# Four conditioned transformer layers with split-precision attention over eight sequences

A Trainium2 kernel in raw Bass, and a series of changes to it. Each change is traced through the code, then its result is given.

The kernel runs 32 steps, one per layer and sequence, through `run_steps`; each engine has its own instruction stream, and counted semaphores order the streams. In a step `score` forms query-by-key scores in `s_bank`, `score_max` takes the negated row maximum into `neg_max`, and `max_turn`, `max_copy` and `max_rows` carry it as two extra rows into `q_stack`. `score_t` then forms key-by-query scores that already include this shift in `st_bank`, `exps` applies the exponential into `probs`, and `values` multiplies by `v_aug`, whose columns of 1.0 give the row sums. Layer 1 is causal: triangular masks `mask_q` and `mask_k`, built on GpSimd at the start, enter the maximum and the shifted scores. Projections, the MLP of the previous step and the inputs of the next steps are interleaved with this work.

## The inputs

The reference program's inputs, by name, type and shape:

~~~text
x: float32 [8, 256, 256]
cond_1024: float32 [8, 256]
L0_cond_W_ada: float32 [256, 1536]
L0_cond_b_ada: float32 [1536]
L0_cond_Wq: float32 [256, 256]
L0_cond_bq: float32 [256]
L0_cond_Wk: float32 [256, 256]
L0_cond_bk: float32 [256]
L0_cond_Wv: float32 [256, 256]
L0_cond_bv: float32 [256]
L0_cond_Wo: float32 [256, 256]
L0_cond_bo: float32 [256]
L0_cond_W1: float32 [256, 1024]
L0_cond_b1: float32 [1024]
L0_cond_W2: float32 [1024, 256]
L0_cond_b2: float32 [256]
L1_cond_Wqkv: float32 [256, 768]
L1_cond_Wproj: float32 [256, 256]
L1_cond_bproj: float32 [256]
L1_cond_W1: float32 [256, 1024]
L1_cond_b1: float32 [1024]
L1_cond_W2: float32 [1024, 256]
L1_cond_b2: float32 [256]
L1_cond_g1: float32 [256]
L1_cond_be1: float32 [256]
L1_cond_g2: float32 [256]
L1_cond_be2: float32 [256]
L1_cond_Wada: float32 [256, 1536]
L1_cond_bada: float32 [1536]
L2_cond_ln_g: float32 [256]
L2_cond_ln_b: float32 [256]
L2_cond_Wg: float32 [256, 256]
L2_cond_bg: float32 [256]
L2_cond_Wb: float32 [256, 256]
L2_cond_bb: float32 [256]
L2_cond_Wqkv: float32 [768, 256]
L2_cond_bqkv: float32 [768]
L2_cond_Wp: float32 [256, 256]
L2_cond_bp: float32 [256]
L2_cond_W1: float32 [1024, 256]
L2_cond_b1: float32 [1024]
L2_cond_W2: float32 [256, 1024]
L2_cond_b2: float32 [256]
L3_cond_Wqkv: float32 [256, 768]
L3_cond_bqkv: float32 [768]
L3_cond_Wproj: float32 [256, 256]
L3_cond_bproj: float32 [256]
L3_cond_W1: float32 [256, 1024]
L3_cond_b1: float32 [1024]
L3_cond_W2: float32 [1024, 256]
L3_cond_b2: float32 [256]
L3_cond_Wt: float32 [256, 1536]
L3_cond_bt: float32 [1536]
L3_cond_g1: float32 [256]
L3_cond_be1: float32 [256]
L3_cond_g2: float32 [256]
L3_cond_be2: float32 [256]
~~~

## The kernel

This version passes the check below. Parts that the changes do not touch are left out, as marked.

~~~python
from contextlib import ExitStack
import numpy as np
import concourse.bass as bass
from concourse import mybir
P = 128
B, N, D, H, FF = 8, 256, 256, 16, 1024
HD = D // H
T = N // P
KT = D // P
FT = FF // P
PAIRS = H // 2
LAYERS = 4
STEPS = LAYERS * B
HAS_MLP = (True, True, False, True)
CAUSAL = (False, True, False, False)
QKV_BIAS = (True, False, True, True)
SCORE_SCALE = (HD ** -0.5, HD ** -0.5, 1.0, HD ** -0.5)
MOD_STEP = (0, B, 2 * B + 1)
EPS = 1e-5
MASKED = -1e30
KB = 3 * 2 * HD
KM = KB + 2
# ... lines 23 to 25 left out
ALU = mybir.AluOpType
ACT = mybir.ActivationFunctionType
AX = mybir.AxisListType
VECS = {}
# ... lines 30 to 37 left out
NVEC = sum(c for _, c in VECS.values())
O_QKV, O_O = 0, KT * 3 * D
O_1 = O_O + KT * D
O_2 = O_1 + KT * FF
WCOLS = O_2 + FT * D
ADA = 6 * D
NROW = 5
NPAR = 4
class Step:
    def __init__(self, off, reg=None):
        self.off, self.reg = off, reg
        self.layer, self.par = off // B, off % 2
    def back(self, n):
        return Step(self.off - n, self.reg)
    def ahead(self, n):
        return Step(self.off + n, self.reg)
    @property
    def exists(self):
        return self.reg is not None or 0 <= self.off < STEPS
    @property
    def seq(self):
        b = self.off % B
        return b if self.reg is None else self.reg + b
    @property
    def wrapped_seq(self):
        return self.seq if self.reg is None else (self.reg + self.off % B) % B
    def _value(self, first, per, c):
        value = first * per + c
        if self.reg is None:
# ... lines 67 to 69 left out
    def count(self, per, c):
        return self._value(self.off, per, c)
    def mlp(self, per, c):
        return self._value(self.off - (B if self.layer > 2 else 0), per, c)
def cond_seq_blocks(nc, x, cond_t, vecs, rows, ada, weights, out):
    par_dram = nc.dram_tensor("par_dram", (LAYERS, B, NPAR, D), F32).ap()
    qk_dram = nc.dram_tensor("qk_dram", (2, 4, KT, P, N), F32).ap()
    with ExitStack() as ctx:
        def sb(name, shape, dt=F32):
            return ctx.enter_context(nc.sbuf_tensor(name, shape, dt))
        def sb_at(name, shape, offset):
            return nc.alloc_sbuf_tensor_at(name, shape, F32, offset=offset)
        def sem(name):
            return ctx.enter_context(nc.semaphore(name))
# ... lines 84 to 102 left out
        par_sb = [sb(f"par_sb{i}", [P, NPAR, D]) for i in range(2)]
        q_stack = [sb(f"q_stack{i}", [P, H, N]) for i in range(2)]
        k_stack = [sb(f"k_stack{i}", [P, PAIRS, N]) for i in range(2)]
        v_aug = [sb(f"v_aug{i}", [P, T, H, 2 * HD]) for i in range(2)]
        xn1 = sb("xn1", [P, T, D])
        ht1 = sb("ht1", [P, KT, N])
        ht2 = sb("ht2", [P, KT, N])
        q_hi, q_lo, k_hi, k_lo = (sb(n, [P, KT, N]) for n in ("q_hi", "q_lo", "k_hi", "k_lo"))
        neg_max = sb("neg_max", [P, T, H])
        max_parts = sb("max_parts", [P, 2, T, 2, H // 2])
        max_t = [sb(f"max_t{i}", [H, N]) for i in range(2)]
# ... lines 114 to 119 left out
        hid = sb("hid", [P, FT, N])
        xg = [sb(f"xg{i}", [P, T, D]) for i in range(2)]
        ht2_raw = xn2
        x1 = xg[0]
        prod = sb("prod", [P, T, D])
        row_t = prod[0:B]
        stats = sb("stats", [P, 2, T, 6])
        mv = sb("mv", [P, 2, T, 2])
        veps = sb("veps", [P, 2, T])
        rstd = sb("rstd", [P, 2, T])
        eps_c = sb("eps_c", [P, T])
        half_c = sb("half_c", [P, T])
        table_out = sb("table_out", [P, 1])
        ident = sb("ident", [P, P])
        ident_b = sb("ident_b", [P, P], BF16)
        mask_q = sb("mask_q", [P, T * P])
        mask_k = sb("mask_k", [P, 2, P], BF16)
        dense = [ctx.enter_context(nc.psum_tensor(f"dense{i}", [P, 512], F32)) for i in range(2)]
        s_bank = [ctx.enter_context(nc.psum_tensor(f"s_bank{i}", [P, 512], F32)) for i in range(2)]
        st_bank = [ctx.enter_context(nc.psum_tensor(f"st_bank{i}", [P, 512], F32)) for i in range(2)]
        o_bank = [ctx.enter_context(nc.psum_tensor(f"o_bank{i}", [P, 512], F32)) for i in range(2)]
        cond_ld, vec_ld, row_ld, ada_first_ld, ada_ld = (
            sem(n) for n in ("cond_ld", "vec_ld", "row_ld", "ada_first_ld", "ada_ld"))
        wqkv_ld = [sem(f"wqkv_ld{l}") for l in range(LAYERS)]
        w_ld = [sem(f"w_ld{l}") for l in range(LAYERS)]
        w2_ld = [sem(f"w2_ld{l}") for l in range(LAYERS)]
        x_ld = [sem(f"x_ld{i}") for i in range(3)]
        consts, cleared, q_filled, kv_filled = sem("consts"), sem("cleared"), sem("q_filled"), sem("kv_filled")
        mod_cols = sem("mod_cols")
        w1_hi_sb, w1_split = sem("w1_hi_sb"), sem("w1_split")
        silu_exp, silu_chain, silu_done = sem("silu_exp"), sem("silu_chain"), sem("silu_done")
        mod_ps, mod_chain, mod_done, par_st = sem("mod_ps"), sem("mod_chain"), sem("mod_done"), sem("par_st")
        par_ld = sem("par_ld")
        ln1_stats, ln1_mv, ln1_veps, ln1_rstd, xn1_done = (
            sem(n) for n in ("ln1_stats", "ln1_mv", "ln1_veps", "ln1_rstd", "xn1_done"))
        ln2_stats, ln2_mv, ln2_veps, ln2_rstd, xn2_done = (
            sem(n) for n in ("ln2_stats", "ln2_mv", "ln2_veps", "ln2_rstd", "xn2_done"))
        ht1_ps, ht1_sb, q_ps, k_ps, v_ps = (sem(n) for n in ("ht1_ps", "ht1_sb", "q_ps", "k_ps", "v_ps"))
        q_hi_sb, q_lo_sb, k_hi_sb, k_lo_sb, v_sb = (
            sem(n) for n in ("q_hi_sb", "q_lo_sb", "k_hi_sb", "k_lo_sb", "v_sb"))
        q_spill, k_spill, stack_ld = sem("q_spill"), sem("k_spill"), sem("stack_ld")
        s_ps, s_max, max_hi, max_lo, max_ps, max_sb, max_ld = (
            sem(n) for n in ("s_ps", "s_max", "max_hi", "max_lo", "max_ps", "max_sb", "max_ld"))
        st_ps, p_sb, o_ps, o_copy, ot_ps, rec_sb, ao_sb = (
            sem(n) for n in ("st_ps", "p_sb", "o_ps", "o_copy", "ot_ps", "rec_sb", "ao_sb"))
        aot_ps, aot_sb, proj_ps, prod1, xg1, x1_done = (
            sem(n) for n in ("aot_ps", "aot_sb", "proj_ps", "prod1", "xg1", "x1_done"))
        mod1_now, mod2_now = sem("mod1_now"), sem("mod2_now")
        ht2_ps, ht2_raw_sb, ht2_hi_sb, ht2_sb, w1_ps, gelu_sb, w2_ps, prod2, xg2, x2_done = (
            sem(n) for n in ("ht2_ps", "ht2_raw_sb", "ht2_hi_sb", "ht2_sb", "w1_ps", "gelu_sb", "w2_ps", "prod2", "xg2", "x2_done"))
        out_st = sem("out_st")
        def col(l, name, i):
            c = VECS[l, name][0] + i
            return vec[:, c:c + 1]
        def w_qkv(l, kt, c0, c1):
            return w_sb[l % 2][:, O_QKV + kt * 3 * D + c0:O_QKV + kt * 3 * D + c1]
        def w_o(l, kt):
            return w_sb[l % 2][:, O_O + kt * D:O_O + (kt + 1) * D]
        def w_1(l, parts, kt, j):
            return parts[l % 2][:, kt, j * P:(j + 1) * P].bitcast(F32R)
        def w_2(l, j):
            return w_sb[l % 2][:, O_2 + j * D:O_2 + (j + 1) * D]
        def wait(eng, s, value):
            if not isinstance(value, int) or value > 0:
                eng.wait_ge(s, value)
        def inputs_of(a):
            return a.exists and (a.reg is not None or a.off > 1)
        def modulation_of(g):
            return MOD_STEP.index(g.off) + 1 if g.reg is None and g.off in MOD_STEP else None
        def modulations_before(g):
            return 1 + sum(m < g.off for m in MOD_STEP)
        def run_steps(eng, step, after=None):
            def single(g):
                step(g)
                if after:
                    after(g)
            for l in range(LAYERS):
                first = B - 1 if CAUSAL[l] else 3
                for b in range(first):
                    single(Step(l * B + b))
                if CAUSAL[l]:
                    single(Step(l * B + B - 1))
                    continue
                with eng.Fori(0, B - 1 - first, 2) as r:
                    r = nc.s_assert_within(r, 0, B - 3 - first, skip_runtime_bounds_check_because="the loop's last value")
                    step(Step(l * B + first, r))
                    step(Step(l * B + first + 1, r))
                single(Step(l * B + B - 1))
        def max_rows(eng, g, half):
            wait(eng, max_sb, g.count(2, half + 1))
            h0 = half * H // 2
            for part in range(2):
                dst = q_stack[g.par][KB + part:KB + part + 1, h0:h0 + H // 2, :]
                src = max_t[half][part * H // 2:(part + 1) * H // 2, :]
                eng.dma_start(dst, src).then_inc(max_ld, 16)
        def cols_bank(l, norm):
            return s_bank[norm] if l == 0 else dense[0]
        def split3(ap):
            return ap.rearrange("p (a n) -> p a n", a=2)
        block = ctx.enter_context(nc.Block())
        @block.sync
        def _(sp):
            def load_weights(l, c0, c1, loaded):
                sp.dma_start(w_sb[l % 2][:, c0:c1], weights[l][:, c0:c1]).then_inc(loaded[l], 16)
# ... lines 224 to 235 left out
            def store_rows(l):
                sp.wait_ge(mod_done, l + 1)
                sp.dma_start(par_dram[l], row_out[:]).then_inc(par_st, 16)
# ... lines 239 to 249 left out
            def rows_of(a, part):
                return qk_dram[a.par, part].rearrange("t (j r) n -> r (t j) n", j=4)
            def stack(a):
# ... lines 253 to 260 left out
                for quad, part in enumerate((2, 3, 2)):
                    sp.dma_start(k_stack[a.par][quad:quad + KB - 2:3], rows_of(a, part)).then_inc(stack_ld, 16)
            def step(g):
                a, c, done = g.ahead(1), g.back(1), g.back(2)
                mlp = c.exists and HAS_MLP[c.layer]
                if inputs_of(a):
                    spill(a)
                    stack(a)
                if g.reg is None:
                    wait(sp, x2_done, done.count(1, 1))
                sp.wait_ge(par_st, 16 * (g.layer + 1))
                src = par_dram[g.layer].rearrange("b r d -> b (r d)")[bass.ds(g.seq, 1) if g.reg is not None else slice(g.seq, g.seq + 1)]
                sp.dma_start(par_sb[g.par][:].rearrange("p r d -> p (r d)"),
                             src.rearrange("b n -> (b n)").partition_broadcast(P)).then_inc(par_ld, 16)
                if done.exists and done.layer == LAYERS - 1:
                    store(done)
                if mlp:
                    max_rows(sp, g, 1)
                if a.exists and HAS_MLP[g.layer]:
                    max_rows(sp, a, 0)
            def store(c):
# ... lines 282 to 287 left out
            def after(g):
                l, last_layer = g.layer, g.layer == LAYERS - 1
                if g.off == l * B:
                    wait(sp, x2_done, g.back(1).count(1, 1))
                    if HAS_MLP[l] and l > 0:
                        load_weights(l, O_2, WCOLS, w2_ld)
                    if not last_layer:
                        load_weights(l + 1, 0, O_O, wqkv_ld)
                if modulation_of(g):
                    store_rows(modulation_of(g))
                    next_modulation(modulation_of(g) + 1)
                if g.off == l * B + B - 1 and not last_layer:
                    load_weights(l + 1, O_O, O_2 if HAS_MLP[l + 1] else O_1, w_ld)
            spill(Step(0))
            sp.wait_ge(q_filled, 2)
            sp.wait_ge(kv_filled, 4)
            stack(Step(0))
            store_rows(0)
            spill(Step(1))
            sp.wait_ge(stack_ld, 144)
            stack(Step(1))
            sp.wait_ge(max_ld, 32)
            next_modulation(1)
            run_steps(sp, step, after)
            for i in (Step(STEPS - 2), Step(STEPS - 1)):
                sp.wait_ge(x2_done, i.count(1, 1))
                store(i)
            sp.wait_ge(out_st, 16 * B)
        @block.gpsimd
        def _(pool):
            nc.gpsimd.memset(ident[:], 0.0).then_inc(cleared, 1)
            nc.gpsimd.memset(ident_b[:], 0.0).then_inc(cleared, 1)
            nc.gpsimd.memset(mask_q[:], 0.0).then_inc(cleared, 1)
            nc.gpsimd.memset(mask_k[:], 0.0).then_inc(cleared, 1)
            nc.gpsimd.memset(eps_c[:], EPS).then_inc(consts, 1)
            nc.gpsimd.memset(half_c[:], -0.5).then_inc(consts, 1)
            pool.wait_ge(cleared, 4)
            for m in (ident, ident_b):
                nc.gpsimd.affine_select(out=m[:], in_=m[:], compare_op=ALU.not_equal, fill=1.0, base=0,
                                        pattern=[[-1, P]], channel_multiplier=1).then_inc(consts, 1)
            m = mask_q[:, P:2 * P]
            nc.gpsimd.affine_select(out=m, in_=m, compare_op=ALU.is_ge, fill=MASKED, base=0,
                                    pattern=[[-1, P]], channel_multiplier=1).then_inc(consts, 1)
            nc.gpsimd.affine_select(out=mask_k[:], in_=mask_k[:], compare_op=ALU.is_ge, fill=MASKED, base=0,
                                    pattern=[[0, 2], [1, P]], channel_multiplier=-1).then_inc(consts, 1)
            pool.wait_ge(consts, 2)
            def fill_stack(i):
                nc.gpsimd.memset(q_stack[i][:], 0.0).then_inc(q_filled, 1)
            def power(i, which, mv_s, veps_s, rstd_s):
                wait(pool, mv_s, i.count(1, 1))
                nc.gpsimd.tensor_tensor(veps[:, which, :], mv[:, which, :, 1], eps_c[:], ALU.add).then_inc(veps_s, 1)
                wait(pool, veps_s, i.count(1, 1))
                nc.gpsimd.tensor_tensor(rstd[:, which, :], veps[:, which, :], half_c[:], ALU.pow).then_inc(rstd_s, 1)
            def addend(c, which, s):
                if which:
                    src = x1[:]
                else:
                    src = (x_sb[:, bass.ds(c.seq, 1)] if c.reg is not None else x_sb[:, c.seq:c.seq + 1])[:, 0]
                row = 2 * which + 1
                nc.gpsimd.tensor_tensor(xg[which][:], src, par_sb[c.par][:, row:row + 1, :].to_broadcast([P, T, D]),
                                        ALU.add).then_inc(s, 1)
            def pick(i, norm, s):
                m = mod[:, i.layer, norm]
                src = m[:, :, :, bass.ds(i.seq, 1)] if i.reg is not None else m[:, :, :, i.seq:i.seq + 1]
                nc.gpsimd.tensor_copy(mod_now[:, norm], src).then_inc(s, 1)
            def split_w1(l):
                before = l - (l > 2)
                pool.wait_ge(w_ld[l], 16)
                if before:
                    pool.wait_ge(w2_ps, before * B)
                for i in range(FT // 2):
                    cols = slice(2 * i * P, 2 * (i + 1) * P)
                    raw = w_sb[l % 2][:, O_1:O_2].rearrange("p (k f) -> p k f", k=KT)[:, :, cols]
                    hi, lo = w1_hi[l % 2][:, :, cols], w1_lo[l % 2][:, :, cols]
                    nc.gpsimd.tensor_copy(hi.bitcast(F32R), raw).then_inc(w1_hi_sb, 1)
                    pool.wait_ge(w1_hi_sb, before * FT // 2 + i + 1)
                    nc.gpsimd.tensor_tensor(lo.bitcast(F32R), raw, hi, ALU.subtract).then_inc(w1_split, 1)
            def step(g):
                c, a, n = g.back(1), g.ahead(1), g.ahead(2)
                if inputs_of(a):
                    pool.wait_ge(mod_cols, 2 * (a.layer + 1))
                    if g.reg is None:
                        wait(pool, ht1_sb, a.count(1, 0))
                    pick(a, 0, mod1_now)
                if c.exists:
                    power(c, 1, ln2_mv, ln2_veps, ln2_rstd)
                    if c.layer != 2:
                        pick(c, 1, mod2_now)
                    addend(c, 1, xg2)
                    if g.reg is None and g.off % B == 1 and g.layer > 0 and HAS_MLP[g.layer]:
                        split_w1(g.layer)
                wait(pool, par_ld, g.count(16, 16))
                if n.exists:
                    power(n, 0, ln1_mv, ln1_veps, ln1_rstd)
                else:
                    wait(pool, xg2, c.count(1, 1))
                    wait(pool, xn2_done, c.count(1, 1))
                addend(g, 0, xg1)
            power(Step(0), 0, ln1_mv, ln1_veps, ln1_rstd)
            pool.wait_ge(mod_cols, 1)
            pick(Step(0), 0, mod1_now)
            power(Step(1), 0, ln1_mv, ln1_veps, ln1_rstd)
            pool.wait_ge(ht1_sb, 1)
            pick(Step(1), 0, mod1_now)
            fill_stack(0)
# ... lines 393 to 400 left out
        def _(act):
            act.wait_ge(cond_ld, 16)
            nc.scalar.activation(silu_t[:], cond_sb[:], ACT.Exp, scale=-1.0).then_inc(silu_exp, 1)
            def hi_part(a, which, ps, bank, dst, done, spilled):
                wait(act, spilled, a.count(32, 0))
                wait(act, ps, a.count(1, 1))
# ... lines 407 to 414 left out
            def query_hi(a):
                hi_part(a, "bq", q_ps, 0, q_hi, q_hi_sb, q_spill)
            def key_hi(a):
                hi_part(a, "bk", k_ps, 1, k_hi, k_hi_sb, k_spill)
            def value_copy(a):
# ... lines 420 to 423 left out
                src = o_bank[1][:].rearrange("p (t h d) -> p t h d", t=T, h=H)
                nc.scalar.activation(v_aug[a.par][:, :, :, 0:HD], src, ACT.Copy).then_inc(v_sb, 1)
            def modulate(i, norm, bank, ready, v, dst, done):
                wait(act, ready, v)
                src = split3(bank[:])
# ... lines 429 to 432 left out
            def modulate1(a):
                wait(act, v_ps, a.count(1, 0))
                wait(act, mod1_now, a.count(1, 1))
                modulate(a, 0, o_bank[1], ht1_ps, a.count(1, 1), ht1, ht1_sb)
            def modulate2(c):
                wait(act, mod2_now, c.mlp(1, 1))
                modulate(c, 1, dense[0], ht2_ps, c.mlp(1, 1), ht2_raw, ht2_raw_sb)
# ... lines 440 to 453 left out
            def bring_table(func):
                nc.scalar.activation(table_out[:], eps_c[:, 0:1], func)
# ... lines 456 to 465 left out
            def exps(g, *pairs):
                l = g.layer
                for p in pairs:
                    if p % 2 == 0:
                        wait(act, o_ps, g.count(4, p // 2 - 1) if p >= 4 else g.count(4, p // 2 + 3 - 4))
                    for kt in range(T):
                        wait(act, st_ps, g.count(16, 2 * p + kt + 1))
                        q0 = P if CAUSAL[l] and kt else 0
                        src = split3(st_bank[kt][:])[:, :, q0:N]
                        nc.scalar.activation(probs[p % 4][:, kt, :, q0:N], src, ACT.Exp,
                                             scale=SCORE_SCALE[l]).then_inc(p_sb, 1)
            def step(g):
                c, a = g.back(1), g.ahead(1)
                inputs, mlp = inputs_of(a), c.exists and HAS_MLP[c.layer]
                if inputs:
                    modulate1(a)
                if mlp:
                    exps(g, 0)
                    if inputs:
                        query_hi(a)
                    exps(g, 1)
                    if inputs:
                        key_hi(a)
                else:
                    max_rows(act, g, 0)
                    if inputs:
                        query_hi(a)
                        key_hi(a)
                    exps(g, 0, 1)
                exps(g, 2, 3)
                if mlp:
                    modulate2(c)
                if inputs:
                    value_copy(a)
                if mlp:
                    bring_table(ACT.Gelu)
                    gelus(c)
                    bring_table(ACT.Exp)
                else:
                    max_rows(act, g, 1)
                exps(g, 4, 5, 6, 7)
                ao_transposed(g)
            act.wait_ge(consts, 1)
            act.wait_ge(vec_ld, 16)
            nc.scalar.activation(bv_scaled[:], vec[:, VECS[2, "bv"][0]:VECS[2, "bv"][0] + KT], ACT.Copy,
                                 scale=D ** -0.5).then_inc(silu_exp, 1)
            act.wait_ge(silu_exp, 2)
            for first in (Step(0), Step(1)):
# ... lines 514 to 521 left out
        def _(dve):
            def fill_stack(i):
                nc.vector.memset(k_stack[i][:], 1.0).then_inc(kv_filled, 1)
                nc.vector.memset(v_aug[i][:], 1.0).then_inc(kv_filled, 1)
            fill_stack(0)
            dve.wait_ge(silu_exp, 1)
            nc.vector.tensor_scalar(silu_t[:], silu_t[:], 1.0, None, ALU.add).then_inc(silu_chain, 1)
            dve.wait_ge(silu_chain, 1)
            nc.vector.reciprocal(silu_t[:], silu_t[:]).then_inc(silu_chain, 1)
# ... lines 531 to 533 left out
            def link(ins):
                chained[0] += 1
                ins.then_inc(mod_chain, 1)
                dve.wait_ge(mod_chain, chained[0])
            def modulation_cols(l, norms=(0, 1)):
                dve.wait_ge(vec_ld, 16)
                dve.wait_ge(mod_ps, 3 * l + 1 + norms[-1])
                cols = cols_bank(l, norms[0])[:, 0:64].rearrange("p (c b) -> p c b", b=B)
                tt, stt = nc.vector.tensor_tensor, nc.vector.scalar_tensor_tensor
                n0, n1 = norms[0], norms[-1] + 1
                if l == 2:
                    def vec_of(name):
                        c = VECS[l, name][0]
                        return vec[:, c:c + KT].unsqueeze(2).to_broadcast([P, KT, B])
                    fac, add = mod[:, l, 0, 0], mod[:, l, 0, 1]
                    tt(mod_t[:, 0], cols[:, 0:KT], vec_of("bg"), ALU.add)
                    link(tt(mod_t[:, 1], cols[:, KT:2 * KT], vec_of("bb"), ALU.add))
                    tt(fac, mod_t[:, 0], vec_of("lg"), ALU.mult)
                    link(tt(add, mod_t[:, 0], vec_of("lb"), ALU.mult))
                    ins = tt(add, add, mod_t[:, 1], ALU.add)
                else:
                    def vec_of(name, per_norm, i):
                        c = VECS[l, name][0]
                        v = vec[:, c:c + 2 * per_norm * KT].rearrange("p (n s t) -> p n s t", n=2, s=per_norm)
                        return v[:, n0:n1, i].unsqueeze(3).to_broadcast([P, n1 - n0, KT, B])
                    shift, scale = (cols.rearrange("p (n s t) b -> p n s t b", n=2, s=2)[:, n0:n1, i] for i in range(2))
                    fac, add = (mod[:, l, n0:n1, i] for i in range(2))
                    def scale_plus_one():
                        for n in range(n1 - n0):
                            ins = stt(fac[:, n], scale[:, n], 1.0, vec_of("ada", 3, 1)[:, n], ALU.add, ALU.add)
                        return ins
                    if l == 0:
                        scale_plus_one()
                        ins = tt(add, shift, vec_of("ada", 3, 0), ALU.add)
                    else:
                        tt(mod_t[:, n0:n1], shift, vec_of("ada", 3, 0), ALU.add)
                        link(scale_plus_one())
                        link(tt(add, fac, vec_of("g1", 2, 1), ALU.mult))
                        tt(fac, fac, vec_of("g1", 2, 0), ALU.mult)
                        ins = tt(add, add, mod_t[:, n0:n1], ALU.add)
                ins.then_inc(mod_cols, len(norms))
                dve.wait_ge(mod_cols, 2 * l + 1 + norms[-1])
            def modulation_rows(l):
# ... lines 577 to 583 left out
                if l == 2:
                    link(nc.vector.tensor_tensor(row_t[:, 0], r[:, 0], row_in[:, 0], ALU.add))
                    nc.vector.tensor_tensor(row_out[:, 2], row_t[:, 0], row_in[:, 1], ALU.mult)
                    nc.vector.tensor_copy(row_out[:, 0], row_in[:, 4])
                    nc.vector.tensor_copy(row_out[:, 1], row_in[:, 4])
                    link(nc.vector.tensor_tensor(row_t[:, 1], r[:, 1], row_in[:, 2], ALU.add))
                    link(nc.vector.tensor_tensor(row_t[:, 0], row_t[:, 0], row_in[:, 3], ALU.mult))
                    nc.vector.tensor_tensor(row_out[:, 3], row_t[:, 0], row_t[:, 1], ALU.add).then_inc(mod_done, 1)
                else:
                    link(nc.vector.tensor_tensor(row_out[:, 0], r[:, 0], row_in[:, 0], ALU.add))
                    link(nc.vector.tensor_tensor(row_out[:, 2], r[:, 1], row_in[:, 2], ALU.add))
                    nc.vector.tensor_tensor(row_out[:, 1], row_out[:, 0], row_in[:, 1], ALU.mult)
                    nc.vector.tensor_tensor(row_out[:, 3], row_out[:, 2], row_in[:, 3], ALU.mult).then_inc(mod_done, 1)
                dve.wait_ge(mod_done, l + 1)
            def x_of(i):
                return x_sb[:, bass.ds(i.wrapped_seq, 1)][:, 0] if i.reg is not None else x_sb[:, i.seq]
            def norm_stats(src, which, s):
                for t in range(T):
                    ins = nc.vector.bn_stats(stats[:, which, t], src[:, t])
                ins.then_inc(s, 1)
# ... lines 604 to 611 left out
                                                  ALU.subtract, ALU.mult)
                ins.then_inc(s, 1)
            def ln1_a(i):
                if i.layer == 0:
                    for q in range(3):
                        if q <= min(i.off, 2):
                            dve.wait_ge(x_ld[q], 32 if q == 2 else 16)
                norm_stats(x_of(i), 0, ln1_stats)
            def ln1_c(i):
                wait(dve, ht1_ps, i.count(1, 0))
                normalize(i, x_of(i), 0, ln1_rstd, xn1, xn1_done)
            def score_max(g, j):
                p, qt = j // 2, j % 2
                wait(dve, s_ps, g.count(16, j + 1))
                bank = s_bank[(j + (j >= 8)) % 2]
                if CAUSAL[g.layer]:
                    for e in range(2):
                        s = bank[:, e * N:e * N + (qt + 1) * P]
                        ins = nc.vector.tensor_tensor_reduce(
                            out=s, in0=s, in1=mask_q[:, (1 - qt) * P:2 * P], scale=-1.0, scalar=-MASKED,
                            op0=ALU.add, op1=ALU.min, accum_out=neg_max[:, qt, 2 * p + e:2 * p + e + 1])
                    ins.then_inc(s_max, 1)
                else:
                    nc.vector.tensor_reduce(neg_max[:, qt, 2 * p:2 * p + 2], split3(bank[:]), AX.X, ALU.max,
                                            negate=True).then_inc(s_max, 1)
            def max_split(g, half):
                h0 = half * H // 2
                hi = max_parts[:, half, :, 0]
                lo = max_parts[:, half, :, 1]
                src = neg_max[:, :, h0:h0 + H // 2]
                wait(dve, max_ps, g.count(2, half + 1 - 2))
                wait(dve, s_max, g.count(16, 8 * half + 8))
                nc.vector.tensor_copy(hi.bitcast(F32R), src).then_inc(max_hi, 1)
                wait(dve, max_hi, g.count(2, half + 1))
                nc.vector.tensor_tensor(lo.bitcast(F32R), src, hi, ALU.subtract).then_inc(max_lo, 1)
            def max_copy(g, half):
                wait(dve, max_ps, g.count(2, half + 1))
                wait(dve, max_ld, g.count(64, 32 * half + 32 - 64))
                nc.vector.tensor_copy(max_t[half][:], s_bank[half % 2][0:H, 0:N]).then_inc(max_sb, 1)
            def lo_part(a, which, bank, ready, hi, dst, s, spilled):
                l = a.layer
                wait(dve, spilled, a.count(32, 0))
                wait(dve, ready, a.count(1, 1))
                src = split3(dense[bank][:])
                if QKV_BIAS[l]:
                    for t in range(KT):
                        ins = nc.vector.scalar_tensor_tensor(dst[:, t].bitcast(F32R), src[:, t], col(l, which, t), hi[:, t],
                                                             ALU.add, ALU.subtract)
                else:
                    ins = nc.vector.tensor_tensor(dst[:].bitcast(F32R), src, hi[:], ALU.subtract)
                ins.then_inc(s, 1)
            def times_gate(c, src, row, s):
                for t in range(T):
                    ins = nc.vector.tensor_tensor(prod[:, t], src[:, t], par_sb[c.par][:, row], ALU.mult)
                ins.then_inc(s, 1)
            def residual(c, dst, src, which, ready, s):
                wait(dve, ready, c.count(1, 1))
                nc.vector.tensor_tensor(dst, src, xg[which][:], ALU.add).then_inc(s, 1)
            def first_residual(c):
                wait(dve, proj_ps, c.count(1, 1))
                wait(dve, par_ld, c.count(16, 16))
                wait(dve, x2_done, c.count(1, 0))
                if c.layer == 2:
                    residual(c, x1[:], split3(o_bank[0][:]), 0, xg1, x1_done)
                else:
                    times_gate(c, split3(o_bank[0][:]), 0, prod1)
                    wait(dve, prod1, c.mlp(1, 1))
                    residual(c, x1[:], prod[:], 0, xg1, x1_done)
# ... lines 680 to 712 left out
            def query_lo(a):
                lo_part(a, "bq", 0, q_hi_sb, q_hi, q_lo, q_lo_sb, q_spill)
            def key_lo(a):
                lo_part(a, "bk", 1, k_hi_sb, k_hi, k_lo, k_lo_sb, k_spill)
            def maxima(g, *tiles):
                for j in tiles:
                    score_max(g, j)
# ... lines 720 to 855 left out
        def _(pe):
            mm, tr = nc.tensor.matmul, nc.tensor.transpose
            def modulation_cols(l, norms=(0, 1)):
                if l == 0 and norms == (0,):
                    pe.wait_ge(ada_first_ld, 16)
                else:
                    pe.wait_ge(ada_ld, 16 * (l + 1))
                pe.wait_ge(cond_ld, 16)
                if l in (1, 3):
                    pe.wait_ge(silu_done, 1)
                cs = silu_sb if l in (1, 3) else cond_sb
                for norm in (0,) if l == 2 else norms:
                    for i in range(2 * KT):
                        ch, to = norm * 3 * KT + i, (norm * 2 * KT + i) * B
                        for kt in range(KT):
                            ins = mm(cols_bank(l, norm)[:, to:to + B], ada_cols(l, kt, ch * P, (ch + 1) * P), cs[:, kt],
                                     start=kt == 0, stop=kt == KT - 1)
                ins.then_inc(mod_ps, len(norms))
# ... lines 874 to 881 left out
            def ada_cols(l, kt, c0, c1):
                return ada_sb[:, kt, c0:c1]
            def transposed(bank, src, ready):
                for t in range(T):
                    for kt in range(KT):
                        ins = tr(bank[:, kt * N + t * P:kt * N + (t + 1) * P], src[:, t, kt * P:(kt + 1) * P], ident[:])
                ins.then_inc(ready, 1)
            def ht1_t(a):
                wait(pe, xn1_done, a.count(1, 1))
                wait(pe, v_sb, a.count(1, 0))
                wait(pe, ao_sb, a.count(4, 4 - 2 * 4))
                transposed(o_bank[1], xn1, ht1_ps)
            def q_product(a, t):
# ... lines 895 to 900 left out
                qk_product(a, 0, t, 0, q_ps)
            def qk_product(a, which, t, bank, ready):
                for kt in range(KT):
                    c0 = which * D + t * P
# ... lines 905 to 908 left out
            def k_product(a):
                wait(pe, k_lo_sb, a.count(1, 0))
                c = a.back(2)
                if c.off > 0 or c.reg is not None:
                    wait(pe, prod2, c.count(1, 0))
                for t in range(KT):
                    qk_product(a, 1, t, 1, k_ps)
            def v_product(a, t):
                for kt in range(KT):
                    ins = mm(o_bank[1][:, t * D:(t + 1) * D], ht1[:, kt, t * P:(t + 1) * P],
                             w_qkv(a.layer, kt, 2 * D, 3 * D), start=kt == 0, stop=kt == KT - 1)
                if t == T - 1:
                    ins.then_inc(v_ps, 1)
            def ao_turn(g):
                wait(pe, ao_sb, g.count(4, 4))
                transposed(o_bank[0], ao, aot_ps)
# ... lines 925 to 938 left out
            def mlp_up(c, a, i, k):
                if k == 0:
                    if i == 0:
                        wait(pe, ht2_sb, c.mlp(1, 1))
                        if a is not None and a.exists:
                            wait(pe, k_lo_sb, a.count(1, 1))
                    elif i > 1:
# ... lines 946 to 950 left out
                for n, (w, h) in enumerate(terms):
                    ins = mm(dense[(i + 1) % 2][:, k * N:(k + 1) * N], w, h.bitcast(F32R),
                             start=n == 0, stop=n == len(terms) - 1)
                if k == 1:
                    ins.then_inc(w1_ps, 1)
            def mlp_down(c, lo, hi):
                for i in range(lo, hi):
# ... lines 958 to 961 left out
                    if i == 6:
                        wait(pe, gelu_sb, c.mlp(4, 4))
                    ins = mm(dense[1][:, t * D:(t + 1) * D], hid[:, j, t * P:(t + 1) * P], w_2(c.layer, j),
                             start=j == 0, stop=j == FT - 1)
                    if i == T * FT - 1:
                        ins.then_inc(w2_ps, 1)
            def score(g, *tiles):
                for j in tiles:
                    p, qt = j // 2, j % 2
                    pos = j + (j >= 8)
                    if j == 0:
                        wait(pe, stack_ld, g.count(144, 144))
                        wait(pe, s_max, g.count(16, 0))
                    elif j == 1:
                        wait(pe, max_sb, g.count(2, 0))
                    elif j == 9:
                        wait(pe, max_sb, g.count(2, 1))
                    elif j == 8:
                        wait(pe, s_max, g.count(16, 8))
                    else:
                        wait(pe, s_max, g.count(16, j - 1))
                    bank = s_bank[pos % 2]
                    k1 = P if CAUSAL[g.layer] and qt == 0 else N
                    for e in range(2):
                        ins = mm(bank[:, e * N:e * N + k1],
                                 q_stack[g.par][0:KB, 2 * p + e, qt * P:(qt + 1) * P].bitcast(F32R),
                                 k_stack[g.par][0:KB, p, 0:k1].bitcast(F32R), start=True, stop=True)
                    ins.then_inc(s_ps, 1)
            def max_turn(g, half):
                wait(pe, max_lo, g.count(2, half + 1))
                wait(pe, s_max, g.count(16, 7 if half == 0 else 16))
                for qt in range(T):
                    ins = tr(s_bank[half % 2][0:H, qt * P:(qt + 1) * P],
                             max_parts[:, half, qt].rearrange("p a h -> p (a h)"), ident[:])
                ins.then_inc(max_ps, 1)
            def stacks(g, p, kt, q0):
                return (k_stack[g.par][0:KM, p, kt * P:(kt + 1) * P].bitcast(F32R),
                        q_stack[g.par][0:KM, 2 * p:2 * p + 2, q0:N].bitcast(F32R))
            def score_t(g, *pairs):
                for p in pairs:
                    if p == 0:
                        wait(pe, max_ld, g.count(64, 32))
                    if p == PAIRS // 2:
                        wait(pe, max_ld, g.count(64, 64))
                    if CAUSAL[g.layer]:
                        first, second = (split3(b[:]) for b in st_bank)
                        wait(pe, p_sb, g.count(16, 2 * p - 1))
                        mm(first, *stacks(g, p, 0, 0), start=True, stop=False)
                        mm(first[:, :, 0:P], ident_b[:], mask_k[:], start=False, stop=True).then_inc(st_ps, 1)
                        wait(pe, p_sb, g.count(16, 2 * p))
                        mm(second[:, :, P:N], ident_b[:], mask_k[:], start=True, stop=False)
                        mm(second[:, :, P:N], *stacks(g, p, 1, P), start=False, stop=True).then_inc(st_ps, 1)
                        continue
                    for kt in range(T):
                        wait(pe, p_sb, g.count(16, 2 * p + kt - 1))
                        mm(split3(st_bank[kt][:]), *stacks(g, p, kt, 0), start=True, stop=True).then_inc(st_ps, 1)
            def values(g, q):
                if q == 0:
                    wait(pe, v_sb, g.count(1, 1))
                if q == 0 and g.off > 0:
                    wait(pe, x1_done, g.count(1, 0))
                elif q == 1:
                    if g.ahead(1).exists:
                        wait(pe, v_sb, g.count(1, 2))
                elif q > 1:
                    wait(pe, ao_sb, g.count(4, q - 1))
                wait(pe, p_sb, g.count(16, 4 * q + 4))
                for kt in range(T):
                    q0 = P if CAUSAL[g.layer] and kt else 0
                    for j in range(4):
                        pr = probs[(2 * q + j // 2) % 4]
                        ins = mm(o_bank[q % 2][32 * j:32 * j + 32, q0:N], v_aug[g.par][:, kt, 4 * q + j, :],
                                 pr[:, kt, j % 2, q0:N], start=kt == 0, stop=kt == T - 1)
                ins.then_inc(o_ps, 1)
            def out_turn(g, q):
                wait(pe, o_copy, g.count(4, q + 1))
                for t in range(T):
                    ins = tr(o_bank[q % 2][:, N + t * P:N + (t + 1) * P], o_sb[q % 2][:, t * P:(t + 1) * P], ident[:])
                ins.then_inc(ot_ps, 1)
            def step(g):
# ... lines 1042 to 1044 left out
                score(g, 8, 9)
                if c.exists and HAS_MLP[c.layer]:
                    projection(c, 0)
                    projection(c, 1)
# ... lines 1049 to 1163 left out
                    score(a, 6)
                    out_turn(g, 3)
                    score(a, 7)
                    ao_turn(g)
                    if n.exists:
                        ht1_t(n)
                    max_turn(a, 0)
                    if modulated:
                        modulation_rows(modulated)
            def products(a):
                q_product(a, 0)
                q_product(a, 1)
                k_product(a)
                for t in range(T):
                    v_product(a, t)
            pe.wait_ge(consts, 6)
            first = Step(0)
            ht1_t(first)
            modulation_cols(0, (0,))
            modulation_cols(0, (1,))
            products(first)
            pe.wait_ge(q_lo_sb, 1)
            modulation_rows(0)
            ht1_t(Step(1))
            pe.wait_ge(mod_done, 1)
            products(Step(1))
            score(first, *range(8))
            max_turn(first, 0)
            run_steps(pe, step)
            last = Step(STEPS - 1)
            for t in range(T):
# ... lines 1195 to 1202 left out
    def tiles(w):
        return w.reshape(-1, P, w.shape[1]).transpose(1, 0, 2)
    def L(l, name):
        return g[f"L{l}_cond_{name}"]
# ... lines 1207 to 1242 left out
def kernel(**inputs):
# ... lines 1244 to 1247 left out
    t = {k: nc.dram_tensor(k, a.shape, mybir.dt.from_np(a.dtype), kind="ExternalInput").ap() for k, a in arrays.items()}
    out = nc.dram_tensor("out", (B, N, D), F32, kind="ExternalOutput").ap()
# ... lines 1250 to 1253 left out
~~~

## The check

Each version is built for the chip and then run in the instruction-level simulator with its race detector on. The run must end, and the outputs must be finite and agree with the reference within bounds. A version can fail by a data race (a PSUM bank conflict among them), a semaphore race, a deadlock, NaN or inf, wrong values, a read of memory that it has not written, or a refusal by the build. The simulator fills memory that was never written with NaN and refuses most reads of bytes that still belong to an earlier tile.

## Change 1, to the kernel above

~~~diff
--- before.py
+++ after.py
@@ -325,9 +325,8 @@
             for m in (ident, ident_b):
                 nc.gpsimd.affine_select(out=m[:], in_=m[:], compare_op=ALU.not_equal, fill=1.0, base=0,
                                         pattern=[[-1, P]], channel_multiplier=1).then_inc(consts, 1)
-            m = mask_q[:, P:2 * P]
-            nc.gpsimd.affine_select(out=m, in_=m, compare_op=ALU.is_ge, fill=MASKED, base=0,
-                                    pattern=[[-1, P]], channel_multiplier=1).then_inc(consts, 1)
+            nc.gpsimd.affine_select(out=mask_q[:], in_=mask_q[:], compare_op=ALU.is_ge, fill=MASKED, base=0,
+                                    pattern=[[0, 2], [-1, P]], channel_multiplier=1).then_inc(consts, 1)
             nc.gpsimd.affine_select(out=mask_k[:], in_=mask_k[:], compare_op=ALU.is_ge, fill=MASKED, base=0,
                                     pattern=[[0, 2], [1, P]], channel_multiplier=-1).then_inc(consts, 1)
             pool.wait_ge(consts, 2)
~~~

The change runs the `affine_select` for `mask_q` over the whole buffer with the pattern `[[0, 2], [-1, P]]`, where it covered only columns `P:2 * P`. Two things are to be checked: whether that two-level pattern fits the `[P, T * P]` operand `mask_q[:]`, and whether the `neg_max` that `score_max` forms at `qt == 1` from both halves of `mask_q` is a sound shift for `exps`.

`mask_q` is declared `sb("mask_q", [P, T * P])`, 256 columns, and `[[0, 2], [-1, P]]` counts 2 × 128 = 256 elements in the same order. At partition p and inner index j the kept case is p - j >= 0, and the outer step of 0 repeats it. The wait on `cleared` and the increment of `consts` are unchanged. The operand fits, but columns 0 to 127 now hold a triangle where they held zeros.

At `qt == 1`, `score_max` reads `mask_q[:, (1 - qt) * P:2 * P]`, all 256 columns. Partition p is query 128 + p, which may see every key from 0 to 127, yet keys p + 1 to 127 now carry `MASKED`. For p = 0 the maximum covers keys 0 and 128 out of 129 allowed ones.

`score_t` masks only `first[:, :, 0:P]` in `st_bank[0]`, so for query 128 the 127 skipped keys stay there, shifted by a maximum that does not bound them. `exps` scales by 0.25, and a raw excess above about 355 leaves the fp32 range: the exponential of `st_bank[0]` becomes infinite.

Verdict: it produces NaN or inf.

Result: the version produced NaN or inf.

~~~text
NonfiniteError: dt.float32@st_bank0_set:[[512, 128], [1, 512]]_acted has 3 nonfinite elements, 0.00457763671875%
~~~

## Change 2, to the kernel above

~~~diff
--- before.py
+++ after.py
@@ -132,7 +132,7 @@
         table_out = sb("table_out", [P, 1])
         ident = sb("ident", [P, P])
         ident_b = sb("ident_b", [P, P], BF16)
-        mask_q = sb("mask_q", [P, T * P])
+        mask_q = sb("mask_q", [P, 2, P], BF16)
         mask_k = sb("mask_k", [P, 2, P], BF16)
         dense = [ctx.enter_context(nc.psum_tensor(f"dense{i}", [P, 512], F32)) for i in range(2)]
         s_bank = [ctx.enter_context(nc.psum_tensor(f"s_bank{i}", [P, 512], F32)) for i in range(2)]
@@ -194,12 +194,9 @@
                 if after:
                     after(g)
             for l in range(LAYERS):
-                first = B - 1 if CAUSAL[l] else 3
+                first = 3
                 for b in range(first):
                     single(Step(l * B + b))
-                if CAUSAL[l]:
-                    single(Step(l * B + B - 1))
-                    continue
                 with eng.Fori(0, B - 1 - first, 2) as r:
                     r = nc.s_assert_within(r, 0, B - 3 - first, skip_runtime_bounds_check_because="the loop's last value")
                     step(Step(l * B + first, r))
@@ -325,9 +322,8 @@
             for m in (ident, ident_b):
                 nc.gpsimd.affine_select(out=m[:], in_=m[:], compare_op=ALU.not_equal, fill=1.0, base=0,
                                         pattern=[[-1, P]], channel_multiplier=1).then_inc(consts, 1)
-            m = mask_q[:, P:2 * P]
-            nc.gpsimd.affine_select(out=m, in_=m, compare_op=ALU.is_ge, fill=MASKED, base=0,
-                                    pattern=[[-1, P]], channel_multiplier=1).then_inc(consts, 1)
+            nc.gpsimd.affine_select(out=mask_q[:], in_=mask_q[:], compare_op=ALU.is_ge, fill=MASKED, base=0,
+                                    pattern=[[0, 2], [-1, P]], channel_multiplier=1).then_inc(consts, 1)
             nc.gpsimd.affine_select(out=mask_k[:], in_=mask_k[:], compare_op=ALU.is_ge, fill=MASKED, base=0,
                                     pattern=[[0, 2], [1, P]], channel_multiplier=-1).then_inc(consts, 1)
             pool.wait_ge(consts, 2)
@@ -624,16 +620,9 @@
                 p, qt = j // 2, j % 2
                 wait(dve, s_ps, g.count(16, j + 1))
                 bank = s_bank[(j + (j >= 8)) % 2]
-                if CAUSAL[g.layer]:
-                    for e in range(2):
-                        s = bank[:, e * N:e * N + (qt + 1) * P]
-                        ins = nc.vector.tensor_tensor_reduce(
-                            out=s, in0=s, in1=mask_q[:, (1 - qt) * P:2 * P], scale=-1.0, scalar=-MASKED,
-                            op0=ALU.add, op1=ALU.min, accum_out=neg_max[:, qt, 2 * p + e:2 * p + e + 1])
-                    ins.then_inc(s_max, 1)
-                else:
-                    nc.vector.tensor_reduce(neg_max[:, qt, 2 * p:2 * p + 2], split3(bank[:]), AX.X, ALU.max,
-                                            negate=True).then_inc(s_max, 1)
+                k1 = P if CAUSAL[g.layer] and qt == 0 else N
+                nc.vector.tensor_reduce(neg_max[:, qt, 2 * p:2 * p + 2], split3(bank[:])[:, :, 0:k1], AX.X, ALU.max,
+                                        negate=True).then_inc(s_max, 1)
             def max_split(g, half):
                 h0 = half * H // 2
                 hi = max_parts[:, half, :, 0]
@@ -981,7 +970,8 @@
                     else:
                         wait(pe, s_max, g.count(16, j - 1))
                     bank = s_bank[pos % 2]
-                    k1 = P if CAUSAL[g.layer] and qt == 0 else N
+                    causal = CAUSAL[g.layer]
+                    k1 = P if causal and qt == 0 else N
                     for e in range(2):
                         ins = mm(bank[:, e * N:e * N + k1],
                                  q_stack[g.par][0:KB, 2 * p + e, qt * P:(qt + 1) * P].bitcast(F32R),
@@ -994,27 +984,22 @@
                     ins = tr(s_bank[half % 2][0:H, qt * P:(qt + 1) * P],
                              max_parts[:, half, qt].rearrange("p a h -> p (a h)"), ident[:])
                 ins.then_inc(max_ps, 1)
-            def stacks(g, p, kt, q0):
-                return (k_stack[g.par][0:KM, p, kt * P:(kt + 1) * P].bitcast(F32R),
-                        q_stack[g.par][0:KM, 2 * p:2 * p + 2, q0:N].bitcast(F32R))
             def score_t(g, *pairs):
                 for p in pairs:
                     if p == 0:
                         wait(pe, max_ld, g.count(64, 32))
                     if p == PAIRS // 2:
                         wait(pe, max_ld, g.count(64, 64))
-                    if CAUSAL[g.layer]:
-                        first, second = (split3(b[:]) for b in st_bank)
-                        wait(pe, p_sb, g.count(16, 2 * p - 1))
-                        mm(first, *stacks(g, p, 0, 0), start=True, stop=False)
-                        mm(first[:, :, 0:P], ident_b[:], mask_k[:], start=False, stop=True).then_inc(st_ps, 1)
-                        wait(pe, p_sb, g.count(16, 2 * p))
-                        mm(second[:, :, P:N], ident_b[:], mask_k[:], start=True, stop=False)
-                        mm(second[:, :, P:N], *stacks(g, p, 1, P), start=False, stop=True).then_inc(st_ps, 1)
-                        continue
                     for kt in range(T):
                         wait(pe, p_sb, g.count(16, 2 * p + kt - 1))
-                        mm(split3(st_bank[kt][:]), *stacks(g, p, kt, 0), start=True, stop=True).then_inc(st_ps, 1)
+                        causal = CAUSAL[g.layer]
+                        q0 = P if causal and kt else 0
+                        bank = split3(st_bank[kt][:])
+                        ins = mm(bank[:, :, q0:N], k_stack[g.par][0:KM, p, kt * P:(kt + 1) * P].bitcast(F32R),
+                                 q_stack[g.par][0:KM, 2 * p:2 * p + 2, q0:N].bitcast(F32R), start=True, stop=not causal)
+                        if causal:
+                            ins = mm(bank[:, :, kt * P:(kt + 1) * P], ident_b[:], mask_k[:], start=False, stop=True)
+                        ins.then_inc(st_ps, 1)
             def values(g, q):
                 if q == 0:
                     wait(pe, v_sb, g.count(1, 1))
~~~

The change runs the causal layer through `Fori`, takes `neg_max` with a plain `tensor_reduce`, makes `mask_q` a BF16 pair, and has `score_t` add `mask_k` after the product. Two things are to be checked: whether the semaphore waits of a causal step hold inside the loop of `run_steps`, and whether `neg_max` over scores without a mask is a safe shift for every causal row.

Layer 1 now runs steps 0, 1, 2 and 7 singly and steps 3 to 6 as two trips of a two-step body, with r = 0 and 2, so `off % 2` keeps its meaning. A causal step still makes 16 increments each of `s_ps`, `s_max`, `st_ps` and `p_sb`, and the mask matmul only takes over the one `st_ps` increment of its tile. The modulation steps 0, 8 and 17 are single steps. The waits hold.

In `score`, `causal` only sets `k1`; no matmul adds `mask_q`, which no printed line reads after its own `affine_select`. `score_max` reduces `0:k1`, so at `qt == 0` query 0 is shifted by the maximum over 128 keys, of which it may use key 0 alone.

`score_t` then adds `mask_k`, and the exponentials of keys 1 to 127 are 0. Key 0 gives exp(0.25 × (score − maximum)), whose argument has no lower bound; under about -104 it is 0 in fp32. The columns of 1.0 in `v_aug` then sum to 0 for that row, and the reciprocal announced by `rec_sb` is infinite.

Verdict: it produces NaN or inf.

Result: the version produced NaN or inf.

~~~text
NonfiniteError: rec has 32 nonfinite elements, 0.1953125%
~~~

## Change 3, to the kernel above

~~~diff
--- before.py
+++ after.py
@@ -160,6 +160,7 @@
         q_spill, k_spill, stack_ld = sem("q_spill"), sem("k_spill"), sem("stack_ld")
         s_ps, s_max, max_hi, max_lo, max_ps, max_sb, max_ld = (
             sem(n) for n in ("s_ps", "s_max", "max_hi", "max_lo", "max_ps", "max_sb", "max_ld"))
+        p_masked = sem("p_masked")
         st_ps, p_sb, o_ps, o_copy, ot_ps, rec_sb, ao_sb = (
             sem(n) for n in ("st_ps", "p_sb", "o_ps", "o_copy", "ot_ps", "rec_sb", "ao_sb"))
         aot_ps, aot_sb, proj_ps, prod1, xg1, x1_done = (
@@ -316,15 +317,12 @@
         @block.gpsimd
         def _(pool):
             nc.gpsimd.memset(ident[:], 0.0).then_inc(cleared, 1)
-            nc.gpsimd.memset(ident_b[:], 0.0).then_inc(cleared, 1)
             nc.gpsimd.memset(mask_q[:], 0.0).then_inc(cleared, 1)
-            nc.gpsimd.memset(mask_k[:], 0.0).then_inc(cleared, 1)
             nc.gpsimd.memset(eps_c[:], EPS).then_inc(consts, 1)
             nc.gpsimd.memset(half_c[:], -0.5).then_inc(consts, 1)
-            pool.wait_ge(cleared, 4)
-            for m in (ident, ident_b):
-                nc.gpsimd.affine_select(out=m[:], in_=m[:], compare_op=ALU.not_equal, fill=1.0, base=0,
-                                        pattern=[[-1, P]], channel_multiplier=1).then_inc(consts, 1)
+            pool.wait_ge(cleared, 2)
+            nc.gpsimd.affine_select(out=ident[:], in_=ident[:], compare_op=ALU.not_equal, fill=1.0, base=0,
+                                    pattern=[[-1, P]], channel_multiplier=1).then_inc(consts, 1)
             m = mask_q[:, P:2 * P]
             nc.gpsimd.affine_select(out=m, in_=m, compare_op=ALU.is_ge, fill=MASKED, base=0,
                                     pattern=[[-1, P]], channel_multiplier=1).then_inc(consts, 1)
~~~

The change declares a semaphore `p_masked`, drops the memsets of `ident_b` and `mask_k` and the `affine_select` of `ident_b`, and lowers the wait on `cleared` to 2. Two things are to be checked: whether `ident_b` and `mask_k` are written before any instruction reads them, and whether the remaining increments of `consts` reach every value that the engines wait for.

`nc.gpsimd.affine_select(out=mask_k[:], in_=mask_k[:], compare_op=ALU.is_ge, fill=MASKED, base=0,` stays in the block and has `mask_k[:]` as its input. The removed `memset` was the only printed write before it. The select fills elements where j - p is negative and keeps its input elsewhere, so it reads bytes that nothing wrote. `ident_b` also has no writer left, although causal steps of `score_t` use it as the stationary operand.

`cleared` gets two increments, from `ident` and `mask_q`, and the lowered wait of 2 is met. `consts` gets five: `eps_c`, `half_c`, `ident`, `mask_q` and `mask_k`. The tensor engine still has `pe.wait_ge(consts, 6)`, which never passes; that is a second fault, a deadlock.

The read of `mask_k` is met first. It stands near the head of GpSimd's stream, behind a wait that two memsets satisfy, and depends on no other engine. The tensor engine's read of `ident_b` lies behind the stuck wait. In its kept half the select would pass those unwritten bytes on into the mask.

Verdict: it reads memory that it has not written, or goes out of bounds.

Result: the version read memory that it had not written, or went out of bounds.

~~~text
RuntimeError: Attempt to read data for sbuf tensor mask_k (id: 68) accessed memory that's uninitialized
~~~

## Change 4, to the kernel above

~~~diff
--- before.py
+++ after.py
@@ -1003,18 +1003,16 @@
                         wait(pe, max_ld, g.count(64, 32))
                     if p == PAIRS // 2:
                         wait(pe, max_ld, g.count(64, 64))
-                    if CAUSAL[g.layer]:
-                        first, second = (split3(b[:]) for b in st_bank)
-                        wait(pe, p_sb, g.count(16, 2 * p - 1))
-                        mm(first, *stacks(g, p, 0, 0), start=True, stop=False)
-                        mm(first[:, :, 0:P], ident_b[:], mask_k[:], start=False, stop=True).then_inc(st_ps, 1)
-                        wait(pe, p_sb, g.count(16, 2 * p))
-                        mm(second[:, :, P:N], ident_b[:], mask_k[:], start=True, stop=False)
-                        mm(second[:, :, P:N], *stacks(g, p, 1, P), start=False, stop=True).then_inc(st_ps, 1)
-                        continue
                     for kt in range(T):
                         wait(pe, p_sb, g.count(16, 2 * p + kt - 1))
-                        mm(split3(st_bank[kt][:]), *stacks(g, p, kt, 0), start=True, stop=True).then_inc(st_ps, 1)
+                        causal = CAUSAL[g.layer]
+                        q0 = P if causal and kt else 0
+                        bank = split3(st_bank[kt][:])
+                        ins = mm(bank[:, :, q0:N], k_stack[g.par][0:KM, p, kt * P:(kt + 1) * P].bitcast(F32R),
+                                 q_stack[g.par][0:KM, 2 * p:2 * p + 2, q0:N].bitcast(F32R), start=True, stop=not causal)
+                        if causal:
+                            ins = mm(bank[:, :, kt * P:(kt + 1) * P], ident_b[:], mask_k[:], start=False, stop=True)
+                        ins.then_inc(st_ps, 1)
             def values(g, q):
                 if q == 0:
                     wait(pe, v_sb, g.count(1, 1))
~~~

The change gives `score_t` one loop over `kt` for all layers, in which a causal layer adds `mask_k` after the score product on both banks. Two things are to be checked: whether the mask matmul with `start=False` accumulates onto columns that the product before it wrote in `st_bank`, and whether the `p_sb` waits and `st_ps` increments still match what `exps` counts.

For `kt == 0` the product with `start=True` writes columns 0 to 255 of both halves of `st_bank[0]`, and the mask goes to `bank[:, :, kt * P:(kt + 1) * P]`, columns 0 to 127 of each half. For `kt == 1`, `q0` is 128: product and mask both cover columns 128 to 255 of each half. The Trainium skill, page "PSUM — Partial Sum Buffer", states that a matmul without the first flag adds where the written bit is set, and that matmuls complete in program order. Each mask column was just written, so it adds. Addition commutes, so having the mask second on `st_bank[1]` leaves the same sum.

The wait value `2 * p + kt - 1` is `2 * p - 1` and then `2 * p`, the count at which `exps` has finished pair p - 1 on that same bank. `ins.then_inc(st_ps, 1)` sits on the last matmul of each tile, which for a causal layer is the mask. That gives 2 per pair and 16 per step, matching the wait `g.count(16, 2 * p + kt + 1)` in `exps`, whose `q0` selects the same written columns.

Verdict: it passes the check.

Result: the version passed the check.

## Change 5, on top of change 4

~~~diff
--- before.py
+++ after.py
@@ -132,7 +132,7 @@
         table_out = sb("table_out", [P, 1])
         ident = sb("ident", [P, P])
         ident_b = sb("ident_b", [P, P], BF16)
-        mask_q = sb("mask_q", [P, T * P])
+        mask_q = sb("mask_q", [P, 2, P], BF16)
         mask_k = sb("mask_k", [P, 2, P], BF16)
         dense = [ctx.enter_context(nc.psum_tensor(f"dense{i}", [P, 512], F32)) for i in range(2)]
         s_bank = [ctx.enter_context(nc.psum_tensor(f"s_bank{i}", [P, 512], F32)) for i in range(2)]
@@ -194,12 +194,9 @@
                 if after:
                     after(g)
             for l in range(LAYERS):
-                first = B - 1 if CAUSAL[l] else 3
+                first = 3
                 for b in range(first):
                     single(Step(l * B + b))
-                if CAUSAL[l]:
-                    single(Step(l * B + B - 1))
-                    continue
                 with eng.Fori(0, B - 1 - first, 2) as r:
                     r = nc.s_assert_within(r, 0, B - 3 - first, skip_runtime_bounds_check_because="the loop's last value")
                     step(Step(l * B + first, r))
@@ -325,9 +322,8 @@
             for m in (ident, ident_b):
                 nc.gpsimd.affine_select(out=m[:], in_=m[:], compare_op=ALU.not_equal, fill=1.0, base=0,
                                         pattern=[[-1, P]], channel_multiplier=1).then_inc(consts, 1)
-            m = mask_q[:, P:2 * P]
-            nc.gpsimd.affine_select(out=m, in_=m, compare_op=ALU.is_ge, fill=MASKED, base=0,
-                                    pattern=[[-1, P]], channel_multiplier=1).then_inc(consts, 1)
+            nc.gpsimd.affine_select(out=mask_q[:], in_=mask_q[:], compare_op=ALU.is_ge, fill=MASKED, base=0,
+                                    pattern=[[0, 2], [-1, P]], channel_multiplier=1).then_inc(consts, 1)
             nc.gpsimd.affine_select(out=mask_k[:], in_=mask_k[:], compare_op=ALU.is_ge, fill=MASKED, base=0,
                                     pattern=[[0, 2], [1, P]], channel_multiplier=-1).then_inc(consts, 1)
             pool.wait_ge(consts, 2)
@@ -624,16 +620,9 @@
                 p, qt = j // 2, j % 2
                 wait(dve, s_ps, g.count(16, j + 1))
                 bank = s_bank[(j + (j >= 8)) % 2]
-                if CAUSAL[g.layer]:
-                    for e in range(2):
-                        s = bank[:, e * N:e * N + (qt + 1) * P]
-                        ins = nc.vector.tensor_tensor_reduce(
-                            out=s, in0=s, in1=mask_q[:, (1 - qt) * P:2 * P], scale=-1.0, scalar=-MASKED,
-                            op0=ALU.add, op1=ALU.min, accum_out=neg_max[:, qt, 2 * p + e:2 * p + e + 1])
-                    ins.then_inc(s_max, 1)
-                else:
-                    nc.vector.tensor_reduce(neg_max[:, qt, 2 * p:2 * p + 2], split3(bank[:]), AX.X, ALU.max,
-                                            negate=True).then_inc(s_max, 1)
+                k1 = P if CAUSAL[g.layer] and qt == 0 else N
+                nc.vector.tensor_reduce(neg_max[:, qt, 2 * p:2 * p + 2], split3(bank[:])[:, :, 0:k1], AX.X, ALU.max,
+                                        negate=True).then_inc(s_max, 1)
             def max_split(g, half):
                 h0 = half * H // 2
                 hi = max_parts[:, half, :, 0]
@@ -981,11 +970,14 @@
                     else:
                         wait(pe, s_max, g.count(16, j - 1))
                     bank = s_bank[pos % 2]
-                    k1 = P if CAUSAL[g.layer] and qt == 0 else N
+                    causal = CAUSAL[g.layer]
+                    k1 = P if causal and qt == 0 else N
                     for e in range(2):
                         ins = mm(bank[:, e * N:e * N + k1],
                                  q_stack[g.par][0:KB, 2 * p + e, qt * P:(qt + 1) * P].bitcast(F32R),
-                                 k_stack[g.par][0:KB, p, 0:k1].bitcast(F32R), start=True, stop=True)
+                                 k_stack[g.par][0:KB, p, 0:k1].bitcast(F32R), start=True, stop=not causal)
+                        if causal:
+                            ins = mm(bank[:, e * N + k1 - P:e * N + k1], ident_b[:], mask_q[:, 0], start=False, stop=True)
                     ins.then_inc(s_ps, 1)
             def max_turn(g, half):
                 wait(pe, max_lo, g.count(2, half + 1))
@@ -994,9 +986,6 @@
                     ins = tr(s_bank[half % 2][0:H, qt * P:(qt + 1) * P],
                              max_parts[:, half, qt].rearrange("p a h -> p (a h)"), ident[:])
                 ins.then_inc(max_ps, 1)
-            def stacks(g, p, kt, q0):
-                return (k_stack[g.par][0:KM, p, kt * P:(kt + 1) * P].bitcast(F32R),
-                        q_stack[g.par][0:KM, 2 * p:2 * p + 2, q0:N].bitcast(F32R))
             def score_t(g, *pairs):
                 for p in pairs:
                     if p == 0:
~~~

The change adds the causal mask to the scores by a matmul with a BF16 `mask_q`, replaces the masked reduction in `score_max` by `tensor_reduce`, loops the causal layer, and removes `stacks`. Two things are to be checked: whether the accumulation groups of both `e` in one `s_bank` keep their sums intact, and whether every wait of a causal step holds inside the `Fori` of `run_steps`.

In `score`, `e == 0` issues its product with `start=True`, then adds `mask_q[:, 0]` on the last 128 of its `k1` columns: 0 to 127 at `qt == 0`, 128 to 255 at `qt == 1`. `e == 1` does the same 256 columns on. Its `start=True` clears written bits across the bank, but the Trainium skill, page "PSUM — Partial Sum Buffer", states that the data stays, and no later matmul of this tile touches the columns of `e == 0`. Both sums stand. Partition p keeps keys j up to p, so `tensor_reduce` over `0:k1` yields the causal maximum. `pe.wait_ge(consts, 6)` covers `mask_q` and `ident_b`.

Layer 1 runs steps 3 to 6 in the loop with r = 0 and 2, which keeps `off % 2`. A causal step still gives 16 each of `s_ps`, `s_max`, `st_ps` and `p_sb`. In the printed lines `CAUSAL` now selects columns and mask matmuls, never a wait, and `HAS_MLP` is True for layers 0 and 1, so the body carries the waits and counts of layer 0's loop, apart from the `x_ld` waits of `ln1_a`, which layer 0 has already met. `after` acts at steps 8 and 15, both single.

Verdict: it passes the check.

Result: the version passed the check.

## Change 6, on top of change 4

~~~diff
--- before.py
+++ after.py
@@ -994,9 +994,6 @@
                     ins = tr(s_bank[half % 2][0:H, qt * P:(qt + 1) * P],
                              max_parts[:, half, qt].rearrange("p a h -> p (a h)"), ident[:])
                 ins.then_inc(max_ps, 1)
-            def stacks(g, p, kt, q0):
-                return (k_stack[g.par][0:KM, p, kt * P:(kt + 1) * P].bitcast(F32R),
-                        q_stack[g.par][0:KM, 2 * p:2 * p + 2, q0:N].bitcast(F32R))
             def score_t(g, *pairs):
                 for p in pairs:
                     if p == 0:
@@ -1005,13 +1002,10 @@
                         wait(pe, max_ld, g.count(64, 64))
                     for kt in range(T):
                         wait(pe, p_sb, g.count(16, 2 * p + kt - 1))
-                        causal = CAUSAL[g.layer]
-                        q0 = P if causal and kt else 0
+                        q0 = P if CAUSAL[g.layer] and kt else 0
                         bank = split3(st_bank[kt][:])
                         ins = mm(bank[:, :, q0:N], k_stack[g.par][0:KM, p, kt * P:(kt + 1) * P].bitcast(F32R),
-                                 q_stack[g.par][0:KM, 2 * p:2 * p + 2, q0:N].bitcast(F32R), start=True, stop=not causal)
-                        if causal:
-                            ins = mm(bank[:, :, kt * P:(kt + 1) * P], ident_b[:], mask_k[:], start=False, stop=True)
+                                 q_stack[g.par][0:KM, 2 * p:2 * p + 2, q0:N].bitcast(F32R), start=True, stop=True)
                         ins.then_inc(st_ps, 1)
             def values(g, q):
                 if q == 0:
@@ -1174,7 +1168,7 @@
                 k_product(a)
                 for t in range(T):
                     v_product(a, t)
-            pe.wait_ge(consts, 6)
+            pe.wait_ge(consts, 5)
             first = Step(0)
             ht1_t(first)
             modulation_cols(0, (0,))
~~~

The change removes the `mask_k` matmul from `score_t`, closes each score group with its single product, deletes `stacks`, and lowers the tensor engine's first wait on `consts` to 5. Two things are to be checked: whether every constant read after that wait is complete when `consts` reaches 5, and whether keys behind the causal diagonal contribute nothing to what `values` sums from `probs`.

`consts` is incremented in the order `eps_c`, `half_c`, `ident`, `ident_b`, `mask_q`, `mask_k`. The Trainium skill, page "GPSIMD Engine Reference", states that a core starts an instruction only after its share of the one before, and that completion needs all eight cores, so at 5 only `mask_k` can be open. In the printed lines the tensor engine now reads `ident` alone of these, the third. `score_max` reads `mask_q`, the fifth, after an `s_ps` increment that the tensor engine issues behind its wait. The lower wait is safe.

`neg_max` in layer 1 still comes from scores plus `mask_q`, the maximum over allowed keys only. `score_t` adds this shift but nothing adds `MASKED` to the product. For query 0 in `st_bank[0]`, key 0 lands at about 0 while keys 1 to 127 hold their score minus that of key 0, with no upper bound.

`exps` takes all columns `q0:N` of that bank at scale 0.25. An excess above about 355 makes the exponential of `st_bank[0]` infinite. Where it stays finite, `values` still sums all 128 keys of the tile, so forbidden keys enter the output.

Verdict: it produces NaN or inf.

Result: the version produced NaN or inf.

~~~text
NonfiniteError: dt.float32@st_bank0_set:[[512, 128], [1, 512]]_acted has 11 nonfinite elements, 0.01678466796875%
~~~
